# Degree totals for row blocks 4 to 7 partly accumulated ahead by DMA, per-block steps rescheduled, and the closing rows redistributed

A Trainium2 kernel in raw Bass, reviewed for correctness before it was run.

## The reference

~~~python
import numpy as np
import jax
import jax.numpy as jnp
def _softmax(x, axis=-1):
    return jax.nn.softmax(x, axis=axis)
def _gelu(x):
    return jax.nn.gelu(x, approximate=True)
def _silu(x):
    return jax.nn.silu(x)
def _sigmoid(x):
    return jax.nn.sigmoid(x)
def _layernorm(x, axis=-1, eps=1e-05):
    m = jnp.mean(x, axis=axis, keepdims=True)
    v = jnp.var(x, axis=axis, keepdims=True)
    return (x - m) / jnp.sqrt(v + eps)
def _scatter_add(tgt, idx, src, axis=0):
    return tgt.at[idx].add(src)
def _segment_sum(src, seg, n):
    return jax.ops.segment_sum(src, seg, n)
kernel_name = 'mk_adj_preln_d1_adj_r2_568cc6'
def setup_inputs(seed: int=0):
    np.random.seed(seed)
    _w = jnp.asarray
    def _rec_inputs():
        import jax
        import jax.numpy as jnp
        _gk = jax.random.key(seed)
        x = 7.22e-05 + 1 * jax.random.normal(jax.random.fold_in(_gk, 1), (4096, 256), jnp.float32)
        _a = jax.random.bernoulli(jax.random.fold_in(_gk, 2), 0.000488281, (4096, 4096))
        _a = jnp.logical_or(_a, jnp.eye(4096, dtype=bool))
        _af = _a.astype(jnp.float32)
        _af = _af * jax.random.uniform(jax.random.fold_in(_gk, 3), (4096, 4096), jnp.float32, 0.05, 1)
        adj = _af
        return (x, adj)
    x, adj = _rec_inputs()
    def _L0_gnn_setup():
        import jax, jax.numpy as jnp
        import numpy as np
        N = 8192
        F_IN = 256
        F_OUT = 256
        key = jax.random.key(seed)
        k = jax.random.split(key, 6)
        h = jax.random.normal(k[0], (N, F_IN), dtype=jnp.float32)
        adj = jax.random.uniform(k[1], (N, N), dtype=jnp.float32)
        W_neigh = jax.random.normal(k[2], (F_OUT, F_IN), dtype=jnp.float32) * (1.0 / np.sqrt(F_IN))
        b_neigh = jax.random.normal(k[3], (F_OUT,), dtype=jnp.float32) * 0.01
        W_self = jax.random.normal(k[4], (F_OUT, F_IN), dtype=jnp.float32) * (1.0 / np.sqrt(F_IN))
        b_self = jax.random.normal(k[5], (F_OUT,), dtype=jnp.float32) * 0.01
        return {'h': h, 'adj': adj, 'W_neigh': W_neigh, 'b_neigh': b_neigh, 'W_self': W_self, 'b_self': b_self}
    _L0_gnn_all = _L0_gnn_setup()
    _L0_gnn_in = {k: v for k, v in _L0_gnn_all.items() if k in ('W_neigh', 'b_neigh', 'W_self', 'b_self')}
    del _L0_gnn_all
    return {'x': x, 'adj': adj, 'L0_gnn_W_neigh': _L0_gnn_in['W_neigh'], 'L0_gnn_b_neigh': _L0_gnn_in['b_neigh'], 'L0_gnn_W_self': _L0_gnn_in['W_self'], 'L0_gnn_b_self': _L0_gnn_in['b_self']}
def reference(x, adj, L0_gnn_W_neigh, L0_gnn_b_neigh, L0_gnn_W_self, L0_gnn_b_self):
    import jax
    import jax.numpy as jnp
    def _L0_gnn_ref(h, adj, W_neigh, b_neigh, W_self, b_self):
        import jax, jax.numpy as jnp
        import numpy as np
        N = 8192
        F_IN = 256
        F_OUT = 256
        deg = jnp.sum(adj, axis=1, keepdims=True) + 1e-05
        adj_norm = adj / deg
        h_neigh = adj_norm @ h
        out = h_neigh @ W_neigh.T + b_neigh + h @ W_self.T + b_self
        return jax.nn.relu(out)
    h = jnp.maximum(_layernorm(x, axis=-1), 0.0)
    x = x + _L0_gnn_ref(h, adj, L0_gnn_W_neigh, L0_gnn_b_neigh, L0_gnn_W_self, L0_gnn_b_self)
    return x
_drawn_inputs = setup_inputs
def setup_inputs(seed=0):
    import zlib
    import numpy as np
    out = dict(_drawn_inputs(seed))
    spreads = {}
    factors = {'L0_gnn_b_neigh': 8.0, 'L0_gnn_b_self': 8.0}
    for name, (base, spread) in spreads.items():
        noise = np.random.default_rng([zlib.crc32(name.encode()), seed]).standard_normal(out[name].shape)
        drawn = base * np.exp(spread * noise) if base else spread * noise
        out[name] = jnp.asarray(drawn.astype(out[name].dtype))
    for name, factor in factors.items():
        out[name] = (out[name] * factor).astype(out[name].dtype)
    return out
~~~

## The kernel before

This version passed the check below.

~~~python
from contextlib import ExitStack
import concourse.bass as bass
from concourse import mybir
P = 128
ALU = mybir.AluOpType
ACT = mybir.ActivationFunctionType
AX = mybir.AxisListType
F32 = mybir.dt.float32
F32R = mybir.dt.float32r
LN_EPS = 1e-5
DEG_EPS = 1e-5
RAW = 6
RING = 4
UJ = 2
UI = 4
WARM = 9
def gnn_layer(nc, x, adj, wn, ws, bn, bs, out):
    _, T, F = x.shape
    Q, U, _, _, _ = adj.shape
    KC = F // P
    R = UI * P
    S = Q * U
    assert U * UJ == T and Q * UI == T and F == 2 * P and Q % 2 == 0 and Q == 8 and U == 16
    order = [(s % 2, s // 2) for s in range(2 * U - 4)] + [(q, u) for q in range(2) for u in range(U - 2, U)]
    order += [(s // U, s % U) for s in range(2 * U, S)]
    last_unit = [max(s for s in range(S) if order[s][0] == q) for q in range(Q)]
    PAIRS = T // 2
    by_dma = [(0, 0), (0, 1), (0, 3), (0, 5), (0, 7), (1, 0), (0, 9), (0, 11)] + [(1, u) for u in (1, 2, 4, 6, 8, 10)]
    dma_from = [5, 8, 11, 15, 18, 20, 22, 25, 27, 29, 31, 34, 37, 40]
    by_vector = [order[s] not in by_dma for s in range(S)]
    vector_added = [sum(by_vector[:s + 1]) for s in range(S)]
    first_added = [min(s for s in range(S) if order[s][0] == q and by_vector[s]) for q in range(Q)]
    own_at = [40, 57, 67, 77, 87, 97, 107, 123]
    weigh_at = [42, 59, 69, 79, 89, 99, 114, 130]
    square_at = [30, 49] + [o - 10 for o in own_at[2:]]
    moves = [2, 3] + [2] * (Q - 2)
    degrees_at = [w + 1 for w in weigh_at[:-1]]
    product_at = [31, 46, 61, 71] + [last_unit[q] + 3 for q in range(4, Q)]
    fold_at = [30, 33] + [last_unit[q] + 1 for q in range(2, Q - 1)]
    halves_at = [(32, 35), (48, 49)]
    flip_at = [37, 50, 55, 66] + [last_unit[q] + 2 for q in range(4, Q - 1)]
    runs_at = [38, 51, 64, 73] + [last_unit[q] + 4 for q in range(4, Q - 1)]
    norm_at = [0, 0, 1, 2] + [2 * p - 5 for p in range(4, PAIRS)]
    make_at = [0, 2, 3] + [2 * p - 2 for p in range(3, PAIRS - 1)] + [2 * PAIRS - 5]
    split_at = [0, 2, 3] + [2 * p - 1 for p in range(3, PAIRS - 1)] + [2 * PAIRS - 4]
    with ExitStack() as ctx:
        def sb(name, shape, dt=F32):
            return ctx.enter_context(nc.sbuf_tensor(name, shape, dt))
        def sem(name):
            return ctx.enter_context(nc.semaphore(name))
        x_sb = sb("x_sb", [P, T, F])
        h_hi = sb("h_hi", [P, T, F], F32R)
        h_lo = sb("h_lo", [P, T, F], F32R)
        adj_raw = sb("adj_raw", [P, RAW, UJ, R])
        adj_hi = sb("adj_hi", [P, RING, UJ, R], F32R)
        adj_lo = sb("adj_lo", [P, RING, UJ, R], F32R)
        shared = sb("shared", [P, 4, UI * F])
        h_row = shared[:, 0, :].rearrange("p (r a f) -> p r a f", r=2, a=2)
        own = shared[:, 1, :].rearrange("p (t f) -> p t f", t=UI)
        total_dma = shared[:, 2:4, :].rearrange("p q (a r) -> p q a r", a=UJ)
        w_hi = sb("w_hi", [P, KC, 2, F], F32R)
        w_lo = sb("w_lo", [P, KC, 2, F], F32R)
        p_hi = sb("p_hi", [P, KC, R], F32R)
        p_lo = sb("p_lo", [P, KC, R], F32R)
        ht = sb("ht", [P, 2, UI, KC, P], F32R)
        total = sb("total", [P, 2, UJ, R])
        sums = sb("sums", [P, 2, R])
        fold = sb("fold", [P, P])
        in_quarter = sb("in_quarter", [P, UI, 4])
        part = sb("part", [P, R // 32])
        picked = sb("picked", [P, UI, 4])
        b_sum = sb("b_sum", [P, 1, F])
        stats = sb("stats", [P, T, 6])
        mv = sb("mv", [P, T, 2])
        rstd = sb("rstd", [P, T])
        shift = sb("shift", [P, T])
        consts = sb("consts", [P, 3, 2])
        deg = sb("deg", [P, 3, UI])
        w_raw = own[:, :, :].rearrange("p (k w) f -> p k w f", w=2)
        b_raw = sums[:, 0, :].rearrange("p (b f) -> p b f", b=2)
        banks = ctx.enter_context(nc.psum_tensor("banks", [P, 8, 512], F32))
        s_x = [sem(f"x_pair_loaded{n}") for n in range(PAIRS)]
        s_x1 = sem("x_second_tile_loaded")
        s_w = sem("w_loaded")
        s_b = sem("b_loaded")
        s_raw = [sem(f"adj_raw_loaded{r}") for r in range(RAW)]
        s_h0 = sem("first_tiles_of_h_ready")
        s_warm = sem("warm_zeroed")
        s_var = sem("first_tiles_variances")
        s_first = sem("first_tiles_offsets")
        s_fold = sem("fold_step_done")
        s_quarter = sem("in_quarter_ready")
        s_flipped = sem("sums_flipped")
        s_part = sem("part_sums_ready")
        s_consts = sem("consts_ready")
        s_whi = sem("w_hi_ready")
        s_wlo = sem("w_lo_ready")
        s_bsum = sem("b_sum_ready")
        s_stats = sem("stats_done")
        s_mv = sem("mv_done")
        s_rstd = sem("rstd_step_done")
        s_minus = sem("minus_means_ready")
        s_norm = sem("norm_ready")
        s_h = sem("h_pair_ready")
        s_hhi = sem("h_hi_ready")
        s_hlo = sem("h_lo_ready")
        s_hi = sem("adj_hi_ready")
        s_lo = sem("adj_lo_ready")
        s_add = sem("unit_added")
        s_dadd = [sem(f"unit_added_by_dma{q}") for q in range(2)]
        s_used = sem("adj_unit_used")
        s_half = sem("first_feature_half_complete")
        s_phi = sem("p_hi_ready")
        s_plo = sem("p_lo_ready")
        s_square = sem("h_squares_turned")
        s_ht = sem("h_turned")
        s_own = sem("own_product_done")
        s_owned = sem("own_product_taken")
        s_ownb = sem("own_with_bias")
        s_folded = sem("total_folded")
        s_both = sem("dma_half_joined")
        s_sums = sem("degree_sums_joined")
        s_summed = sem("degrees_summed")
        s_deg = sem("degree_step_done")
        s_rdeg = sem("rdeg_ready")
        s_weighed = sem("weighed")
        s_joined = sem("rows_joined")
        s_relu = sem("relu_ready")
        s_final = sem("rows_final")
        s_last = sem("last_rows_joined")
        s_tail = [sem(f"last_rows_final{b}") for b in range(UI)]
        s_out = sem("out_stored")
        MAIN = [[0, 1], [2, 3]]
        SMALL = [4, 5]
        SUMMED = 7
        TAIL = [4, 5, 0, 1]
        block = ctx.enter_context(nc.Block())
        @block.sync
        def _(sp):
            def load_x(p):
                sp.dma_start(x_sb[:, 2 * p:2 * p + 2, :], x[:, 2 * p:2 * p + 2, :]).then_inc(s_x[p], 16)
            def load_unit(s):
                q, u = order[s]
                if s >= RAW:
                    old = s - RAW
                    if old == 0:
                        sp.wait_ge(s_used, 1)
                    else:
                        sp.wait_ge(s_hi, old)
                        sp.wait_ge(s_lo, old)
                    if by_vector[old]:
                        sp.wait_ge(s_add, vector_added[old])
                sp.dma_start(adj_raw[:, s % RAW, :, :], adj[q, u, :, :, :]).then_inc(s_raw[s % RAW], 16)
            def store_rows(q):
                rows = slice(q * UI, (q + 1) * UI)
                sp.wait_ge(s_final, q + 1)
                sp.dma_start(out[:, rows, :], x_sb[:, rows, :]).then_inc(s_out, 16)
            sp.dma_start(x_sb[:, 0, :], x[:, 0, :]).then_inc(s_x[0], 16)
            for s in range(S):
                load_unit(s)
                if s in (2, 3, 4):
                    load_x(s)
                if s >= 7 and s % 2 == 1 and (s + 3) // 2 < PAIRS:
                    load_x((s + 3) // 2)
                if s == 9:
                    sp.dma_start(w_raw[:, :, 0, :], wn).then_inc(s_w, 16)
                if s == 11:
                    sp.dma_start(w_raw[:, :, 1, :], ws).then_inc(s_w, 16)
                if s == 13:
                    sp.dma_start(b_raw[:, 0, :], bn.broadcast_to([P, F])).then_inc(s_b, 16)
                    sp.dma_start(b_raw[:, 1, :], bs.broadcast_to([P, F])).then_inc(s_b, 16)
                for q in range(Q - 1):
                    if s == weigh_at[q] + 12:
                        store_rows(q)
            for b in (3, 0, 1):
                row = slice((Q - 1) * UI + b, (Q - 1) * UI + b + 1)
                sp.wait_ge(s_tail[b], 1)
                sp.dma_start(out[:, row, :], x_sb[:, row, :]).then_inc(s_out, 16)
            sp.wait_ge(s_out, 16 * (Q - 1 + UI))
        @block.gpsimd
        def _(pool):
            def norm(p):
                cols = slice(2 * p, 2 * p + 2)
                pool.wait_ge(s_mv, p + 2)
                nc.gpsimd.tensor_tensor(rstd[:, cols], mv[:, cols, 1], consts[:, 0, :], ALU.add).then_inc(s_rstd, 1)
                pool.wait_ge(s_rstd, 2 * p)
                nc.gpsimd.tensor_tensor(rstd[:, cols], rstd[:, cols], consts[:, 1, :], ALU.pow).then_inc(s_rstd, 1)
                nc.gpsimd.tensor_tensor(shift[:, cols], mv[:, cols, 0], consts[:, 2, :], ALU.mult).then_inc(s_minus, 1)
                pool.wait_ge(s_rstd, 2 * p + 1)
                pool.wait_ge(s_minus, p - 1)
                nc.gpsimd.tensor_tensor(shift[:, cols], shift[:, cols], rstd[:, cols], ALU.mult).then_inc(s_norm, 1)
            def add_unit(n):
                q, u = by_dma[n]
                prior = sum(by_dma[m][0] == q for m in range(n))
                pool.wait_ge(s_used, dma_from[n])
                if prior >= 1:
                    pool.wait_ge(s_dadd[q], 16 * prior)
                    pool.dma_start(total_dma[:, q, :, :], adj[q, u, :, :, :], accum_op=ALU.add).then_inc(s_dadd[q], 16)
                else:
                    pool.dma_start(total_dma[:, q, :, :], adj[q, u, :, :, :]).then_inc(s_dadd[q], 16)
            def make_fold(part):
                if part == 0:
                    nc.gpsimd.memset(fold[:, :], 0.0).then_inc(s_fold, 1)
                for n in range(4 * part, 4 + 3 * part):
                    pool.wait_ge(s_fold, n + 1)
                    nc.gpsimd.affine_select(out=fold[:, :], in_=fold[:, :], compare_op=ALU.not_equal, fill=1.0,
                                            base=32 * n - 96, pattern=[[-1, P]], channel_multiplier=1).then_inc(s_fold, 1)
            def add_bias(q):
                pool.wait_ge(s_owned, q + 1)
                if q == 0:
                    pool.wait_ge(s_bsum, 1)
                nc.gpsimd.tensor_tensor(own[:, :, :], own[:, :, :], b_sum[:, :, :].broadcast_to([P, UI, F]), ALU.add) \
                  .then_inc(s_ownb, 1)
            def add_x(q):
                rows = slice(q * UI, (q + 1) * UI)
                pool.wait_ge(s_relu, q + 1)
                nc.gpsimd.tensor_tensor(x_sb[:, rows, :], x_sb[:, rows, :], own[:, :, :], ALU.add).then_inc(s_final, 1)
            for n, value in enumerate((LN_EPS, -0.5, -1.0)):
                nc.gpsimd.memset(consts[:, n, :], value).then_inc(s_consts, 1)
            make_fold(0)
            pool.wait_ge(s_consts, 3)
            for n, cols in enumerate((slice(0, 1), slice(1, 2), slice(2, 4))):
                pool.wait_ge(s_var, n + 1)
                nc.gpsimd.tensor_tensor(rstd[:, cols], rstd[:, cols], consts[:, 1, 0:cols.stop - cols.start], ALU.pow) \
                  .then_inc(s_rstd, 1)
                if n == 0:
                    make_fold(1)
            for s in range(S):
                for p in range(2, PAIRS):
                    if s == norm_at[p]:
                        norm(p)
                for n in range(len(by_dma)):
                    if s == dma_from[n] + 3:
                        add_unit(n)
                for q in range(Q):
                    if s == own_at[q] + 5 and q < Q - 1:
                        add_bias(q)
                    if s == weigh_at[q] + 7 and q < Q - 1:
                        add_x(q)
            add_bias(Q - 1)
            for t in range(2):
                row = (Q - 1) * UI + t
                pool.wait_ge(s_relu, Q + t)
                nc.gpsimd.tensor_tensor(x_sb[:, row, :], x_sb[:, row, :], own[:, t, :], ALU.add).then_inc(s_tail[t], 1)
        @block.scalar
        def _(act):
            def split_unit(s):
                act.wait_ge(s_raw[s % RAW], 16 * (s // RAW + 1))
                if s >= RING:
                    act.wait_ge(s_used, s - RING + 1)
                nc.scalar.activation(adj_hi[:, s % RING, :, :], adj_raw[:, s % RAW, :, :], ACT.Copy).then_inc(s_hi, 1)
            def normalise(t, slot):
                return nc.scalar.activation(slot, x_sb[:, t, :], ACT.Relu, bias=shift[:, t:t + 1], scale=rstd[:, t:t + 1])
            def make_h(p):
                if p == 1:
                    act.wait_ge(s_first, 3)
                else:
                    act.wait_ge(s_norm, p - 1)
                    act.wait_ge(s_hlo, p - 1)
                    if p == 2:
                        act.wait_ge(s_used, 1)
                normalise(2 * p, h_row[:, p % 2, 0, :])
                normalise(2 * p + 1, h_row[:, p % 2, 1, :]).then_inc(s_h, 1)
            def make_first_h():
                for a in range(2):
                    act.wait_ge(s_first, a + 1)
                    normalise(a, h_row[:, 0, a, :]).then_inc(s_h0, 1)
            def split_h(p):
                act.wait_ge(*((s_h0, 2) if p == 0 else (s_h, p)))
                nc.scalar.activation(h_hi[:, 2 * p:2 * p + 2, :], h_row[:, p % 2, :, :], ACT.Copy).then_inc(s_hhi, 1)
            def move_squares(q, n):
                act.wait_ge(s_square, 4 * q + 4)
                if q >= 1:
                    act.wait_ge(s_own, 2 * q)
                low = 1 if q == 0 else 3
                rows = slice(32 * (n // 4), 32 * (n // 4) + 32)
                feats = slice(32 * (n % 4), 32 * (n % 4) + 32)
                nc.scalar.activation(ht[feats, :, :, :, rows].rearrange("p l t k r -> p l (t k) r"),
                                     shared[rows, 0:low + 1:low, :].rearrange("p l (n f) -> p l n f", f=P)[:, :, :, feats],
                                     ACT.Copy).then_inc(s_ht, 1)
            def take_own(q):
                act.wait_ge(s_own, 2 * q + 2)
                if q >= 1:
                    act.wait_ge(s_final, q)
                nc.scalar.activation(own[:, 0:2, :], banks[:, SMALL[0], :].rearrange("p (t f) -> p t f", t=2), ACT.Copy)
                nc.scalar.activation(own[:, 2:4, :], banks[:, SMALL[1], :].rearrange("p (t f) -> p t f", t=2), ACT.Copy) \
                  .then_inc(s_owned, 1)
            def product_high(q):
                if q >= 1:
                    act.wait_ge(s_weighed, 2 * q)
                for k in range(KC):
                    if k == 0:
                        act.wait_ge(s_half, q + 1)
                    else:
                        act.wait_ge(s_used, last_unit[q] + 1)
                    nc.scalar.activation(p_hi[:, k, :], banks[:, MAIN[q % 2][k], :], ACT.Copy).then_inc(s_phi, 1)
            def relu(q):
                act.wait_ge(s_joined, q + 1)
                nc.scalar.activation(own[:, :, :], own[:, :, :], ACT.Relu).then_inc(s_relu, 1)
            act.wait_ge(s_consts, 1)
            nc.scalar.dma_start(x_sb[:, 1, :], x[:, 1, :]).then_inc(s_x1, 16)
            nc.scalar.dma_start(x_sb[:, 2:4, :], x[:, 2:4, :]).then_inc(s_x[1], 16)
            make_first_h()
            split_h(0)
            for s in range(1, S):
                split_unit(s)
                for p in range(1, PAIRS):
                    if s == make_at[p]:
                        make_h(p)
                    if s == split_at[p]:
                        split_h(p)
                if s == 28:
                    act.wait_ge(s_w, 32)
                    nc.scalar.activation(w_hi[:, :, :, :], w_raw[:, :, :, :], ACT.Copy).then_inc(s_whi, 1)
                for q in range(Q):
                    for n in range(16):
                        if s == square_at[q] + 2 + n // moves[q]:
                            move_squares(q, n)
                    if s == own_at[q] + 4:
                        take_own(q)
                    if s == product_at[q]:
                        product_high(q)
                    if s == weigh_at[q] + 6:
                        relu(q)
            product_high(Q - 1)
            for t in range(2):
                act.wait_ge(s_last, t + 1)
                nc.scalar.activation(own[:, t, :], own[:, t, :], ACT.Relu).then_inc(s_relu, 1)
            act.wait_ge(s_tail[2], 1)
            row = slice((Q - 1) * UI + 2, (Q - 1) * UI + 3)
            nc.scalar.dma_start(out[:, row, :], x_sb[:, row, :]).then_inc(s_out, 16)
        @block.vector
        def _(dve):
            def statistics(tiles, need):
                for t in tiles:
                    last = nc.vector.bn_stats(stats[:, t, :], x_sb[:, t, :])
                last.then_inc(s_stats, 1)
                dve.wait_ge(s_stats, need)
                for t in tiles:
                    last = nc.vector.bn_aggr(mv[:, t, :], stats[:, t, :])
                last.then_inc(s_mv, 1)
            def pair_statistics(p):
                dve.wait_ge(s_x[p], 16)
                statistics((2 * p, 2 * p + 1), p + 2)
            def first_variances(cols, n):
                dve.wait_ge(s_mv, n)
                nc.vector.tensor_scalar(rstd[:, cols], mv[:, cols, 1], LN_EPS, None, ALU.add).then_inc(s_var, 1)
            def first_offsets(cols, n):
                dve.wait_ge(s_rstd, n)
                nc.vector.scalar_tensor_tensor(out=shift[:, cols], in0=mv[:, cols, 0], scalar=-1.0, in1=rstd[:, cols],
                                               op0=ALU.mult, op1=ALU.mult).then_inc(s_first, 1)
            def split_h(p):
                dve.wait_ge(s_hhi, p + 1)
                nc.vector.tensor_tensor(h_lo[:, 2 * p:2 * p + 2, :], h_row[:, p % 2, :, :],
                                        h_hi[:, 2 * p:2 * p + 2, :].bitcast(F32), ALU.subtract).then_inc(s_hlo, 1)
            def split_unit(s):
                r = s % RING
                dve.wait_ge(s_hi, s)
                if s >= RING:
                    dve.wait_ge(s_used, s - RING + 1)
                nc.vector.tensor_tensor(adj_lo[:, r, :, :], adj_raw[:, s % RAW, :, :], adj_hi[:, r, :, :].bitcast(F32),
                                        ALU.subtract).then_inc(s_lo, 1)
            def add_unit(s):
                q, u = order[s]
                if s == first_added[q]:
                    if q >= 2:
                        dve.wait_ge(s_folded, q - 1)
                    nc.vector.tensor_copy(total[:, q % 2, :, :], adj_raw[:, s % RAW, :, :]).then_inc(s_add, 1)
                else:
                    dve.wait_ge(s_add, vector_added[s] - 1)
                    nc.vector.tensor_tensor(total[:, q % 2, :, :], total[:, q % 2, :, :], adj_raw[:, s % RAW, :, :],
                                            ALU.add).then_inc(s_add, 1)
            def fold_sums(q):
                dve.wait_ge(s_add, vector_added[last_unit[q]])
                if q == 0:
                    dve.wait_ge(s_bsum, 1)
                if q >= 2:
                    dve.wait_ge(s_flipped, q - 1)
                nc.vector.tensor_tensor(sums[:, q % 2, :], total[:, q % 2, 0, :], total[:, q % 2, 1, :], ALU.add) \
                  .then_inc(s_folded, 1)
            def join_half(q, a):
                dve.wait_ge(s_dadd[q], 16 * sum(b == q for b, _ in by_dma))
                if a == 0:
                    dve.wait_ge(s_folded, q + 1)
                else:
                    dve.wait_ge(s_both, 2 * q + 1)
                nc.vector.tensor_tensor(sums[:, q % 2, :], sums[:, q % 2, :], total_dma[:, q, a, :], ALU.add) \
                  .then_inc(s_both, 1)
            def flip_sums(q):
                if q < 2:
                    dve.wait_ge(s_both, 2 * q + 2)
                else:
                    dve.wait_ge(s_folded, q + 1)
                if q >= 1:
                    dve.wait_ge(s_part, q)
                nc.vector.transpose(total_dma[:, 0, 0, :], sums[:, q % 2, :]).then_inc(s_flipped, 1)
            def sum_runs(q):
                dve.wait_ge(s_flipped, q + 1)
                if q >= 1:
                    dve.wait_ge(s_summed, q)
                nc.vector.tensor_reduce(part[:, :], total_dma[:, 0, 0, :].rearrange("p (c s) -> p c s", s=32), AX.X, ALU.add) \
                  .then_inc(s_part, 1)
            def turn_squares(q, part):
                if part == 0:
                    if q == 0:
                        dve.wait_ge(s_hhi, PAIRS)
                        dve.wait_ge(s_hlo, PAIRS)
                    else:
                        dve.wait_ge(s_ht, 16 * q)
                elif q == 0:
                    dve.wait_ge(s_wlo, 1)
                elif q == 1:
                    dve.wait_ge(s_both, 4)
                source = (h_hi, h_lo)[part]
                place = 0 if part == 0 else 1 if q == 0 else 3
                for n in range(2):
                    tiles = slice(q * UI + 2 * n, q * UI + 2 * n + 2)
                    nc.vector.transpose(shared[:, place, n * 2 * F:(n + 1) * 2 * F],
                                        source[:, tiles, :].bitcast(F32).rearrange("p t f -> p (t f)")).then_inc(s_square, 1)
            def product_low(q):
                for k in range(KC):
                    dve.wait_ge(s_phi, 2 * q + k + 1)
                    nc.vector.tensor_tensor(p_lo[:, k, :], banks[:, MAIN[q % 2][k], :], p_hi[:, k, :].bitcast(F32),
                                            ALU.subtract).then_inc(s_plo, 1)
            def degrees(q):
                dve.wait_ge(s_summed, q + 1)
                if q == 0:
                    dve.wait_ge(s_quarter, 5)
                nc.vector.tensor_tensor(picked[:, :, :], banks[:, SUMMED, 0:R // 32].rearrange("p (t n) -> p t n", n=4),
                                        in_quarter[:, :, :], ALU.mult).then_inc(s_deg, 1)
                dve.wait_ge(s_deg, 3 * q + 1)
                nc.vector.tensor_reduce(deg[:, 2, :], picked[:, :, :], AX.X, ALU.add).then_inc(s_deg, 1)
                dve.wait_ge(s_deg, 3 * q + 2)
                nc.vector.tensor_scalar(deg[:, 0, :], deg[:, 2, :], DEG_EPS, None, ALU.add).then_inc(s_deg, 1)
                dve.wait_ge(s_deg, 3 * q + 3)
                nc.vector.reciprocal(deg[:, 1, :], deg[:, 0, :]).then_inc(s_rdeg, 1)
            def join_rows(q):
                dve.wait_ge(s_weighed, 2 * q + 2)
                dve.wait_ge(s_ownb, q + 1)
                dve.wait_ge(s_rdeg, q + 1)
                for t in range(UI):
                    last = nc.vector.scalar_tensor_tensor(
                        out=own[:, t, :], in0=banks[:, SMALL[t // 2], (t % 2) * F:(t % 2 + 1) * F],
                        scalar=deg[:, 1, t:t + 1], in1=own[:, t, :], op0=ALU.mult, op1=ALU.add)
                last.then_inc(s_joined, 1)
            nc.vector.memset(p_hi[:, 0, :].bitcast(F32), 0.0).then_inc(s_warm, 1)
            nc.vector.memset(in_quarter[:, :, :], 0.0).then_inc(s_quarter, 1)
            dve.wait_ge(s_quarter, 1)
            for n in range(4):
                nc.vector.memset(in_quarter[32 * n:32 * n + 32, :, n], 1.0).then_inc(s_quarter, 1)
            dve.wait_ge(s_x[0], 16)
            statistics((0,), 1)
            first_variances(slice(0, 1), 1)
            dve.wait_ge(s_x1, 16)
            statistics((1,), 2)
            first_variances(slice(1, 2), 2)
            first_offsets(slice(0, 1), 1)
            first_offsets(slice(1, 2), 2)
            pair_statistics(1)
            first_variances(slice(2, 4), 3)
            split_h(0)
            first_offsets(slice(2, 4), 3)
            split_unit(1)
            pair_statistics(2)
            split_unit(2)
            split_h(1)
            pair_statistics(3)
            for s in range(3, S):
                if s < T and (s % 2 == 0 and s < T - 2 or s == T - 3):
                    split_h(order[s][1])
                split_unit(s)
                for p in range(4, PAIRS):
                    if s == norm_at[p]:
                        pair_statistics(p)
                if by_vector[s]:
                    add_unit(s)
                if s == 29:
                    dve.wait_ge(s_whi, 1)
                    nc.vector.tensor_tensor(w_lo[:, :, :, :], w_raw[:, :, :, :], w_hi[:, :, :, :].bitcast(F32),
                                            ALU.subtract).then_inc(s_wlo, 1)
                    dve.wait_ge(s_b, 32)
                    nc.vector.tensor_tensor(b_sum[:, 0, :], b_raw[:, 0, :], b_raw[:, 1, :], ALU.add).then_inc(s_bsum, 1)
                for q in range(Q):
                    if s == square_at[q]:
                        turn_squares(q, 0)
                    if s == square_at[q] + 1:
                        turn_squares(q, 1)
                    if s == product_at[q]:
                        product_low(q)
                for q in range(Q - 1):
                    if s == fold_at[q]:
                        fold_sums(q)
                    for a in range(2):
                        if q < 2 and s == halves_at[q][a]:
                            join_half(q, a)
                    if s == flip_at[q]:
                        flip_sums(q)
                    if s == runs_at[q]:
                        sum_runs(q)
                for q in range(Q):
                    if s == weigh_at[q] + 4:
                        degrees(q)
                    if s == weigh_at[q] + 5:
                        join_rows(q)
            fold_sums(Q - 1)
            flip_sums(Q - 1)
            sum_runs(Q - 1)
            degrees(Q - 1)
            product_low(Q - 1)
            dve.wait_ge(s_ownb, Q)
            dve.wait_ge(s_rdeg, Q)
            for t in range(UI):
                dve.wait_ge(s_weighed, 2 * (Q - 1) + t + 1)
                nc.vector.scalar_tensor_tensor(out=own[:, t, :], in0=banks[:, TAIL[t], 0:F], scalar=deg[:, 1, t:t + 1],
                                               in1=own[:, t, :], op0=ALU.mult, op1=ALU.add).then_inc(s_last, 1)
            for t in range(2, UI):
                row = (Q - 1) * UI + t
                dve.wait_ge(s_last, t + 1)
                nc.vector.scalar_tensor_tensor(out=x_sb[:, row, :], in0=own[:, t, :], scalar=0.0, in1=x_sb[:, row, :],
                                               op0=ALU.max, op1=ALU.add).then_inc(s_tail[t], 1)
        @block.tensor
        def _(pe):
            def first_unit():
                for a in range(UJ):
                    pe.wait_ge(s_raw[0], 16)
                    pe.wait_ge(s_h0, a + 1)
                    for k in range(KC):
                        done = nc.tensor.matmul(banks[:, MAIN[0][k], :], h_row[:, 0, a, k * P:(k + 1) * P],
                                                adj_raw[:, 0, a, :], start=(a == 0), stop=False)
                done.then_inc(s_used, 1)
            def add_unit(s):
                q, u = order[s]
                r = s % RING
                if u == 0 and q >= 2:
                    pe.wait_ge(s_plo, 2 * (q - 1))
                for stage, (m, part) in enumerate(((h_hi, adj_hi), (h_lo, adj_hi), (h_hi, adj_lo))):
                    if stage == 0:
                        pe.wait_ge(s_hi, s)
                        if s < T:
                            pe.wait_ge(s_hhi, u + 1)
                    elif stage == 1:
                        if s < T:
                            pe.wait_ge(s_hlo, u + 1)
                    else:
                        pe.wait_ge(s_lo, s)
                    for k in range(KC):
                        for a in range(UJ):
                            j = UJ * u + a
                            done = nc.tensor.matmul(banks[:, MAIN[q % 2][k], :], m[:, j, k * P:(k + 1) * P], part[:, r, a, :],
                                                    start=(j == 0 and stage == 0), stop=False)
                done.then_inc(s_used, 1)
            def close_block(s):
                q, u = order[s]
                r = s % RING
                if s < T:
                    pe.wait_ge(s_hlo, u + 1)
                pe.wait_ge(s_lo, s)
                for k in range(KC):
                    bank = banks[:, MAIN[q % 2][k], :]
                    feats = slice(k * P, (k + 1) * P)
                    for a in range(UJ):
                        j = UJ * u + a
                        nc.tensor.matmul(bank, h_hi[:, j, feats], adj_hi[:, r, a, :], start=False, stop=False)
                        nc.tensor.matmul(bank, h_lo[:, j, feats], adj_hi[:, r, a, :], start=False, stop=False)
                        done = nc.tensor.matmul(bank, h_hi[:, j, feats], adj_lo[:, r, a, :], start=False, stop=(a == UJ - 1))
                    if k == 0:
                        done.then_inc(s_half, 1)
                done.then_inc(s_used, 1)
            def close_last(k):
                bank = banks[:, MAIN[(Q - 1) % 2][k], :]
                feats = slice(k * P, (k + 1) * P)
                for s in (S - 2, S - 1):
                    pe.wait_ge(s_lo, s)
                    for a in range(UJ):
                        j = UJ * order[s][1] + a
                        last = s == S - 1 and a == UJ - 1
                        nc.tensor.matmul(bank, h_hi[:, j, feats], adj_hi[:, s % RING, a, :], start=False, stop=False)
                        nc.tensor.matmul(bank, h_lo[:, j, feats], adj_hi[:, s % RING, a, :], start=False, stop=False)
                        done = nc.tensor.matmul(bank, h_hi[:, j, feats], adj_lo[:, s % RING, a, :], start=False, stop=last)
                if k == 0:
                    done.then_inc(s_half, 1)
                else:
                    done.then_inc(s_used, 2)
            def own_product(q):
                pe.wait_ge(s_ht, 16 * q + 16)
                if q == 0:
                    pe.wait_ge(s_wlo, 1)
                else:
                    pe.wait_ge(s_joined, q)
                for t in range(UI):
                    for k in range(KC):
                        for n, (part, w) in enumerate(((0, w_hi), (0, w_lo), (1, w_hi))):
                            last = nc.tensor.matmul(banks[:, SMALL[t // 2], (t % 2) * F:(t % 2 + 1) * F], ht[:, part, t, k, :],
                                                    w[:, k, 1, :], start=(k == 0 and n == 0), stop=(k == KC - 1 and n == 2))
                    if t % 2 == 1:
                        last.then_inc(s_own, 1)
            def sum_degrees(q):
                pe.wait_ge(s_part, q + 1)
                if q == 0:
                    pe.wait_ge(s_fold, 8)
                else:
                    pe.wait_ge(s_deg, 3 * q)
                nc.tensor.matmul(banks[:, SUMMED, 0:R // 32], fold[:, :], part[:, :], start=True, stop=True) \
                  .then_inc(s_summed, 1)
            def weigh(q):
                pe.wait_ge(s_plo, 2 * q + 2)
                pe.wait_ge(s_owned, q + 1)
                for t in range(UI):
                    cols = slice(t * P, (t + 1) * P)
                    for k in range(KC):
                        for n, (m, w) in enumerate(((p_hi, w_hi), (p_hi, w_lo), (p_lo, w_hi))):
                            last = nc.tensor.matmul(banks[:, SMALL[t // 2], (t % 2) * F:(t % 2 + 1) * F], m[:, k, cols],
                                                    w[:, k, 0, :], start=(k == 0 and n == 0), stop=(k == KC - 1 and n == 2))
                    if t % 2 == 1:
                        last.then_inc(s_weighed, 1)
            def weigh_last():
                pe.wait_ge(s_owned, Q)
                for k in range(KC):
                    pe.wait_ge(s_plo, 2 * (Q - 1) + k + 1)
                    for t in range(UI):
                        cols = slice(t * P, (t + 1) * P)
                        for n, (m, w) in enumerate(((p_hi, w_hi), (p_hi, w_lo), (p_lo, w_hi))):
                            last = nc.tensor.matmul(banks[:, TAIL[t], 0:F], m[:, k, cols], w[:, k, 0, :],
                                                    start=(k == 0 and n == 0), stop=(k == KC - 1 and n == 2))
                        if k == KC - 1:
                            last.then_inc(s_weighed, 1)
            pe.wait_ge(s_warm, 1)
            for _ in range(WARM):
                nc.tensor.matmul(banks[:, SMALL[0], :], p_hi[:, 0, 0:P], p_hi[:, 0, :], start=True, stop=True)
            first_unit()
            for s in range(1, S - 2):
                if s in last_unit:
                    close_block(s)
                else:
                    add_unit(s)
                for q in range(Q):
                    if s == own_at[q]:
                        own_product(q)
                    if s == weigh_at[q]:
                        weigh(q)
                    if q < Q - 1 and s == degrees_at[q]:
                        sum_degrees(q)
            close_last(0)
            sum_degrees(Q - 1)
            close_last(1)
            weigh_last()
def kernel(x, adj, L0_gnn_W_neigh, L0_gnn_b_neigh, L0_gnn_W_self, L0_gnn_b_self):
    import numpy as np
    import concourse.bacc as bacc
    from concourse.bass_utils import run_bass_kernel_spmd
    x, adj, wn, bn, ws, bs = (np.asarray(a) for a in (
        x, adj, L0_gnn_W_neigh, L0_gnn_b_neigh, L0_gnn_W_self, L0_gnn_b_self))
    N, F = x.shape
    T, Q, U = N // P, N // (UI * P), N // (UJ * P)
    def turned_weights(w):
        return w.T.reshape(F // P, P, F).transpose(1, 0, 2)
    arrays = {
        "x_in": x.reshape(T, P, F).transpose(1, 0, 2),
        "adj_in": adj.reshape(Q, UI * P, U, UJ, P).transpose(0, 2, 4, 3, 1),
        "w_neigh": turned_weights(wn),
        "w_self": turned_weights(ws),
        "b_neigh": bn.reshape(1, F),
        "b_self": bs.reshape(1, F),
    }
    arrays = {name: np.ascontiguousarray(a) for name, a in arrays.items()}
    nc = bacc.Bacc("TRN2", target_bir_lowering=False, num_devices=1)
    args = [nc.dram_tensor(name, a.shape, mybir.dt.from_np(a.dtype), kind="ExternalInput").ap()
            for name, a in arrays.items()]
    args.append(nc.dram_tensor("rows_out", (P, T, F), F32, kind="ExternalOutput").ap())
    gnn_layer(nc, *args)
    result = run_bass_kernel_spmd(nc, [arrays], core_ids=[0])
    rows = result.results[0]["rows_out"]
    return np.ascontiguousarray(rows.transpose(1, 0, 2)).reshape(N, F)
~~~

## The change

The first four adjacency units of row blocks 4 to 7 no longer cost a Vector add each. The GpSimd queue copies one unit and accumulates three more straight into `total` while the previous block is still running, and Vector joins at the fifth unit. With that time freed, the own-product, weighing, square-turning, product, flip and run-sum steps move to new unit numbers. At the end Vector finishes three of the four last row tiles itself, leaving one to ScalarE and GpSimd.

~~~diff
--- before.py
+++ after.py
@@ -26,21 +26,23 @@
     last_unit = [max(s for s in range(S) if order[s][0] == q) for q in range(Q)]
     PAIRS = T // 2
     by_dma = [(0, 0), (0, 1), (0, 3), (0, 5), (0, 7), (1, 0), (0, 9), (0, 11)] + [(1, u) for u in (1, 2, 4, 6, 8, 10)]
     dma_from = [5, 8, 11, 15, 18, 20, 22, 25, 27, 29, 31, 34, 37, 40]
-    by_vector = [order[s] not in by_dma for s in range(S)]
+    pre = {q: [(q, u) for u in range(4)] for q in range(4, Q)}
+    pre_from = [(16 * (q - 1) + d, q, n) for q in pre for n, d in enumerate((2, 6, 10, 13))]
+    by_vector = [order[s] not in by_dma and order[s] not in pre.get(order[s][0], []) for s in range(S)]
     vector_added = [sum(by_vector[:s + 1]) for s in range(S)]
     first_added = [min(s for s in range(S) if order[s][0] == q and by_vector[s]) for q in range(Q)]
-    own_at = [40, 57, 67, 77, 87, 97, 107, 123]
-    weigh_at = [42, 59, 69, 79, 89, 99, 114, 130]
-    square_at = [30, 49] + [o - 10 for o in own_at[2:]]
+    own_at = [40, 56, 68, 79, 89, 98, 108, 123]
+    weigh_at = [44, 60, 72, 83, 93, 102, 114, 130]
+    square_at = [30, 48] + [o - 10 for o in own_at[2:]]
     moves = [2, 3] + [2] * (Q - 2)
     degrees_at = [w + 1 for w in weigh_at[:-1]]
-    product_at = [31, 46, 61, 71] + [last_unit[q] + 3 for q in range(4, Q)]
+    product_at = [31, 46, 62, 74, 85] + [last_unit[q] + 3 for q in range(5, Q)]
     fold_at = [30, 33] + [last_unit[q] + 1 for q in range(2, Q - 1)]
-    halves_at = [(32, 35), (48, 49)]
-    flip_at = [37, 50, 55, 66] + [last_unit[q] + 2 for q in range(4, Q - 1)]
-    runs_at = [38, 51, 64, 73] + [last_unit[q] + 4 for q in range(4, Q - 1)]
+    halves_at = [(32, 35), (47, 48)]
+    flip_at = [37, 51, 55, 66] + [last_unit[q] + 2 for q in range(4, Q - 1)]
+    runs_at = [38, 52, 65, 77, 88] + [last_unit[q] + 4 for q in range(5, Q - 1)]
     norm_at = [0, 0, 1, 2] + [2 * p - 5 for p in range(4, PAIRS)]
     make_at = [0, 2, 3] + [2 * p - 2 for p in range(3, PAIRS - 1)] + [2 * PAIRS - 5]
     split_at = [0, 2, 3] + [2 * p - 1 for p in range(3, PAIRS - 1)] + [2 * PAIRS - 4]
     with ExitStack() as ctx:
@@ -107,8 +109,9 @@
         s_hi = sem("adj_hi_ready")
         s_lo = sem("adj_lo_ready")
         s_add = sem("unit_added")
         s_dadd = [sem(f"unit_added_by_dma{q}") for q in range(2)]
+        s_pre = [sem(f"first_units_added_by_dma{b}") for b in range(2)]
         s_used = sem("adj_unit_used")
         s_half = sem("first_feature_half_complete")
         s_phi = sem("p_hi_ready")
         s_plo = sem("p_lo_ready")
@@ -171,9 +174,9 @@
                     sp.dma_start(b_raw[:, 1, :], bs.broadcast_to([P, F])).then_inc(s_b, 16)
                 for q in range(Q - 1):
                     if s == weigh_at[q] + 12:
                         store_rows(q)
-            for b in (3, 0, 1):
+            for b in (0, 1, 3):
                 row = slice((Q - 1) * UI + b, (Q - 1) * UI + b + 1)
                 sp.wait_ge(s_tail[b], 1)
                 sp.dma_start(out[:, row, :], x_sb[:, row, :]).then_inc(s_out, 16)
             sp.wait_ge(s_out, 16 * (Q - 1 + UI))
@@ -197,8 +200,16 @@
                     pool.wait_ge(s_dadd[q], 16 * prior)
                     pool.dma_start(total_dma[:, q, :, :], adj[q, u, :, :, :], accum_op=ALU.add).then_inc(s_dadd[q], 16)
                 else:
                     pool.dma_start(total_dma[:, q, :, :], adj[q, u, :, :, :]).then_inc(s_dadd[q], 16)
+            def add_ahead(at, q, n):
+                pool.wait_ge(s_used, at)
+                if n == 0:
+                    pool.wait_ge(s_folded, q - 1)
+                    pool.dma_start(total[:, q % 2, :, :], adj[q, n, :, :, :]).then_inc(s_pre[q % 2], 16)
+                else:
+                    pool.wait_ge(s_pre[q % 2], 64 * (q // 2 - 2) + 16 * n)
+                    pool.dma_start(total[:, q % 2, :, :], adj[q, n, :, :, :], accum_op=ALU.add).then_inc(s_pre[q % 2], 16)
             def make_fold(part):
                 if part == 0:
                     nc.gpsimd.memset(fold[:, :], 0.0).then_inc(s_fold, 1)
                 for n in range(4 * part, 4 + 3 * part):
@@ -231,18 +242,20 @@
                         norm(p)
                 for n in range(len(by_dma)):
                     if s == dma_from[n] + 3:
                         add_unit(n)
+                for at, q, n in pre_from:
+                    if s == at + 2:
+                        add_ahead(at, q, n)
                 for q in range(Q):
                     if s == own_at[q] + 5 and q < Q - 1:
                         add_bias(q)
                     if s == weigh_at[q] + 7 and q < Q - 1:
                         add_x(q)
             add_bias(Q - 1)
-            for t in range(2):
-                row = (Q - 1) * UI + t
-                pool.wait_ge(s_relu, Q + t)
-                nc.gpsimd.tensor_tensor(x_sb[:, row, :], x_sb[:, row, :], own[:, t, :], ALU.add).then_inc(s_tail[t], 1)
+            row = (Q - 1) * UI
+            pool.wait_ge(s_relu, Q)
+            nc.gpsimd.tensor_tensor(x_sb[:, row, :], x_sb[:, row, :], own[:, 0, :], ALU.add).then_inc(s_tail[0], 1)
         @block.scalar
         def _(act):
             def split_unit(s):
                 act.wait_ge(s_raw[s % RAW], 16 * (s // RAW + 1))
@@ -315,18 +328,17 @@
                 for q in range(Q):
                     for n in range(16):
                         if s == square_at[q] + 2 + n // moves[q]:
                             move_squares(q, n)
-                    if s == own_at[q] + 4:
+                    if s == min(own_at[q] + 3, S - 1):
                         take_own(q)
                     if s == product_at[q]:
                         product_high(q)
                     if s == weigh_at[q] + 6:
                         relu(q)
             product_high(Q - 1)
-            for t in range(2):
-                act.wait_ge(s_last, t + 1)
-                nc.scalar.activation(own[:, t, :], own[:, t, :], ACT.Relu).then_inc(s_relu, 1)
+            act.wait_ge(s_last, 1)
+            nc.scalar.activation(own[:, 0, :], own[:, 0, :], ACT.Relu).then_inc(s_relu, 1)
             act.wait_ge(s_tail[2], 1)
             row = slice((Q - 1) * UI + 2, (Q - 1) * UI + 3)
             nc.scalar.dma_start(out[:, row, :], x_sb[:, row, :]).then_inc(s_out, 16)
         @block.vector
@@ -361,9 +373,13 @@
                 nc.vector.tensor_tensor(adj_lo[:, r, :, :], adj_raw[:, s % RAW, :, :], adj_hi[:, r, :, :].bitcast(F32),
                                         ALU.subtract).then_inc(s_lo, 1)
             def add_unit(s):
                 q, u = order[s]
-                if s == first_added[q]:
+                if s == first_added[q] and q in pre:
+                    dve.wait_ge(s_pre[q % 2], 64 * (q // 2 - 1))
+                    nc.vector.tensor_tensor(total[:, q % 2, :, :], total[:, q % 2, :, :], adj_raw[:, s % RAW, :, :],
+                                            ALU.add).then_inc(s_add, 1)
+                elif s == first_added[q]:
                     if q >= 2:
                         dve.wait_ge(s_folded, q - 1)
                     nc.vector.tensor_copy(total[:, q % 2, :, :], adj_raw[:, s % RAW, :, :]).then_inc(s_add, 1)
                 else:
@@ -512,9 +528,9 @@
             for t in range(UI):
                 dve.wait_ge(s_weighed, 2 * (Q - 1) + t + 1)
                 nc.vector.scalar_tensor_tensor(out=own[:, t, :], in0=banks[:, TAIL[t], 0:F], scalar=deg[:, 1, t:t + 1],
                                                in1=own[:, t, :], op0=ALU.mult, op1=ALU.add).then_inc(s_last, 1)
-            for t in range(2, UI):
+            for t in range(1, UI):
                 row = (Q - 1) * UI + t
                 dve.wait_ge(s_last, t + 1)
                 nc.vector.scalar_tensor_tensor(out=x_sb[:, row, :], in0=own[:, t, :], scalar=0.0, in1=x_sb[:, row, :],
                                                op0=ALU.max, op1=ALU.add).then_inc(s_tail[t], 1)
~~~

## The check

The check is the build for the chip, then a run in the instruction-level simulator with its race detector on. The run must end, and the outputs must be finite and agree with the reference within bounds. The ways it can end:

A. it passes
B. a data race: two accesses to the same memory (SBUF, PSUM or DRAM) that nothing orders, a PSUM bank conflict among them
C. a semaphore race: a wait that different increments can meet, or an increment or clear that is not ordered with a wait and can change what the wait sees
D. deadlock or hang: instructions wait on each other for ever, whether the build finds the cycle, the simulator stops, or the run times out
E. NaN or inf turns up in an output or on the way
F. wrong values: finite, but they differ from the reference by more than the check allows
G. a read of memory that was never written or still holds another tile's data, or an access out of bounds
H. the build refuses the kernel: no space, an operand or instruction that the hardware rules do not allow, or a check of the builder such as low-precision accumulation
I. the chip stops the program with an error

## The review, before the run

Sizes: Q=8, U=16, S=128, `last_unit`=[29,31,47,63,79,95,111,127]. "PE 98" means that engine's step 98.

**`total` written by DMA (new, riskiest).**
- Blocks q and q-2 share `total[:, q % 2]`. The plain DMA (n=0) follows `pool.wait_ge(s_folded, q - 1)`. `fold_sums(q-2)` is the (q-1)th fold, so the waits 3, 4, 5, 6 name folds 2, 3, 4, 5. Each fold has itself waited for that slot's last Vector add.
- `s_pre[b]`: blocks 4 and 5 take it from 0 to 64, blocks 6 and 7 from 64 to 128. Pool waits `64*(q//2-2)+16*n`: 16/32/48, then 80/96/112. Vector waits `64*(q//2-1)`: 64, then 128. Only one DMA per semaphore is ever in flight.
- Block 6's first increment follows fold 4, which follows Vector's wait for 64, so that wait cannot be met by a later increment.
- The accumulating DMAs never meet unwritten bytes, since n=0 is a plain copy.

**`s_add` and `adj_raw` reuse.** `by_vector`, `vector_added` and `first_added` (16q+4) are all recomputed with `pre`. Skipped units still hold their raw slot through `s_hi` and `s_lo`. The next add waits `vector_added[s] - 1`, which the new first add supplies.

**Deadlock: do the DMAs arrive?** The fourth DMA sits at Pool 63, 79, 95, 111; Vector needs it at 68, 84, 100, 116. Earlier Pool waits reach back no further than ACT 59, 71, 92 and 108. At Pool 79 the DMA precedes `add_x(2)`. No cycle.

**Deadlock: the new schedule, tightest places.**
- `own_product(5)` at PE 98 needs `join_rows(4)` at DVE 98. That step runs `product_low(5)` first, needing `product_high(5)` at ACT 98, which needs PE 93 and 95. Nothing there depends on PE 98's own product.
- `turn_squares(5,0)` at DVE 88 needs `s_ht` 80, finished at ACT 88; those moves need DVE 80 and PE 79.
- Moves for block 5 start at ACT 90 and need `own_product(4)` at PE 89, which needs ACT 88 and DVE 88.
- `take_own` runs at ACT 43,59,71,82,92,101,111,126. `add_x(q-1)` is at Pool 51,67,79,90,100,109,121 and `relu(q-1)` at ACT 50,66,78,89,99,108,120, always earlier.
- `weigh` at PE 44,60,72,83,93,102,114 follows each `take_own`. `product_high(1)` at ACT 46 waits for PE 44.
- Stores at SP 56,72,84,95,105,114,126 all fall inside the loop. Each needs work below the units already loaded.

**Reused buffers.**
- `total_dma[:, 0, 0, :]`: flips 37,51,55,66,81,97,113 alternate with runs 38,52,65,77,88,99,115. The `s_part` and `s_flipped` waits agree.
- `part`: runs 2, 3, 4 at 65, 77, 88 wait for PE 61, 73, 84.
- `shared` place 3: `join_half(1,1)` moved to DVE 48, before `turn_squares(1,1)` at 49, which waits `s_both` 4.
- `sums`: each fold waits for the flip two blocks back, which is earlier in program order.
- `ht`: moves wait `s_own` 2q.

**PSUM.** Units 64, 80, 96, 112 wait `s_plo` 6, 8, 10, 12; `product_low` runs at 62, 74, 85, 98. SMALL is guarded by `s_joined`, `s_owned` and `s_weighed`, bank 7 by `s_deg` and `s_summed`.

**Tail.** `s_relu` reaches 8 once and Pool waits for `Q`. Vector raises `s_tail[1..3]`, Pool raises `s_tail[0]`. `own[:, 0, :]` passes Vector, ACT, Pool; Vector does not touch it again. Stores are 7+3+1=11, matching `16 * (Q - 1 + UI)`.

**Build and numerics.** No new SBUF, two more semaphores, and the same fp32 accumulating-DMA form the old kernel used. The order of the degree sum does not change.

The place deserving least trust is the reuse of `total` and `s_pre` between blocks 4 and 6 and between 5 and 7. Its counts close.

A 90%, B 3%, C 2%, D 3%, E 0.3%, F 0.7%, G 0.4%, H 0.5%, I 0.1%.

Forecast: A

## The result

The version passed the check. It also gave the right result on a Trainium2 chip.

## An earlier try

An earlier version of this change deadlocked:

~~~text
DeadlockException: Deadlock detected!
simulate(): machine quiescent with 44 timeline(s) still parked — deadlock:
  core 0 I-1124: parked on SemWait { wait: SyncWait { sync_type: semaphore, id: 168, ant_name: Some("rows_joined"), wait_mode: sem_ge_imm, wait_value: Some(1), wait_reg: None }, receive_overhead_ns: 8 }
  core 0 I-1126: parked on DeviceAcquire { device: Engine { engine: Activation, component: WAIT_STAGE }, role: OTHER, parts: DeviceParts { mask: 65535, mode: 0 } }
  core 0 I-2184: parked on SemWait { wait: SyncWait { sync_type: semaphore, id: 162, ant_name: Some("dma_half_joined"), wait_mode: sem_ge_imm, wait_value: Some(4), wait_reg: None }, receive_overhead_ns: 7 }
  core 0 I-2185: parked on DeviceAcquire { device: Engine { engine: DVE, component: WAIT_STAGE }, role: OTHER, parts: DeviceParts { mask: 65535, mode: 0 } }
  core 0 I-2187: parked on DeviceAcquire { device: Engine { engine: DVE, component: WAIT_STAGE }, role: OTHER, parts: DeviceParts { mask: 65535, mode: 0 } }
  core 0 I-264: parked on SemWait { wait: SyncWait { sync_type: semaphore, id: 146, ant_name: Some("adj_lo_ready"), wait_mode: sem_ge_imm, wait_value: Some(50), wait_reg: None }, receive_overhead_ns: 0 }
[cut]
~~~

From that version to this one:

~~~diff
--- before.py
+++ after.py
@@ -39,9 +39,9 @@
     degrees_at = [w + 1 for w in weigh_at[:-1]]
     product_at = [31, 46, 62, 74, 85] + [last_unit[q] + 3 for q in range(5, Q)]
     fold_at = [30, 33] + [last_unit[q] + 1 for q in range(2, Q - 1)]
-    halves_at = [(32, 35), (48, 49)]
-    flip_at = [37, 50, 55, 66] + [last_unit[q] + 2 for q in range(4, Q - 1)]
-    runs_at = [38, 51, 65, 77, 88] + [last_unit[q] + 4 for q in range(5, Q - 1)]
+    halves_at = [(32, 35), (47, 48)]
+    flip_at = [37, 51, 55, 66] + [last_unit[q] + 2 for q in range(4, Q - 1)]
+    runs_at = [38, 52, 65, 77, 88] + [last_unit[q] + 4 for q in range(5, Q - 1)]
     norm_at = [0, 0, 1, 2] + [2 * p - 5 for p in range(4, PAIRS)]
     make_at = [0, 2, 3] + [2 * p - 2 for p in range(3, PAIRS - 1)] + [2 * PAIRS - 5]
     split_at = [0, 2, 3] + [2 * p - 1 for p in range(3, PAIRS - 1)] + [2 * PAIRS - 4]
~~~

## Which parts matter

Each of these was run through the same check:

- the change without its part at lines 201 to 235 (from `def make_fold(part):`) of the kernel before: deadlocked ("DeadlockException: Deadlock detected! / simulate(): machine quiescent with 52 timeline(s) still parked — deadlock: /   core 0 I-1252: parked on SemWait { wait: SyncWait { sync_type: semaphore, id: 156, ant_name: Some("h_squares_turned"), wait_mode: sem_ge_imm, wait_value: Some(16), wait_reg: None }, receive_overhead_ns: 4 }")
- the change without its part at lines 241 to 244 (from `for t in range(2):`) of the kernel before: deadlocked ("DeadlockException: Deadlock detected! / simulate(): machine quiescent with 6 timeline(s) still parked — deadlock: /   core 0 I-5080: parked on DeviceAcquire { device: Engine { engine: Pool, component: WAIT_STAGE }, role: OTHER, parts: DeviceParts { mask: 65535, mode: 0 } }")
- the change without its part at lines 319 to 328 (from `if s == own_at[q] + 4:`) of the kernel before: failed with a data race ("RaceCondition: Single-core race (core 0) / READ(shared) without proper synchronization with prior op WRITE(shared) which is Activation instruction #347, but this READ is only synchronized with Activation instructions through #345. / Prior Instruction I-1765 : ACT Activation wait:S[last_rows_joined]>=2 out=[dt.float32@shared_set+1280:[[4096, 128], [1, 256]]] in=[dt.float32@shared_set+1280:[[4096, 128], [1, 256]], 0, 1, 0] func=ActivationFunctionType.Relu  update:S[relu_ready]++1")

## Why

**The schedule, where the earlier try stopped.** On Vector, one loop step runs the `turn_squares` calls first and the `join_half` calls later. `turn_squares(1, 1)` runs at `square_at[1] + 1` and waits `dve.wait_ge(s_both, 4)`. Place 3 of `shared`, which it overwrites, is the same memory as `total_dma[:, 1, :, :]`, so the wait protects `join_half`'s reads.

This change sets `square_at[1]` to 48, so that wait stands at Vector step 49. The fourth increment of `s_both` comes from `join_half(1, 1)`. In the earlier try `halves_at` was `[(32, 35), (48, 49)]`, so the holder stood in the same step 49, behind the waiter on the same queue. Vector waited for its own later instruction with the count at 3.

The print fits: one wait is parked on "dma_half_joined" with "wait_value: Some(4)". `flip_sums(1)` waits for the same value, but it stood at step 50, behind the stopped step.

The other lines are consequences. `relu(0)` at ScalarE step 50 wants "rows_joined" 1, which `join_rows(0)` raises late in Vector step 49. "adj_lo_ready" 50 needs Vector step 50.

Now `halves_at` ends in (47, 48), and both joins stand ahead of step 49. The kernel before was safe because its `square_at[1]` was 49, which put the wait at step 50. The repair also moved `flip_at[1]` and `runs_at[1]` by one; whether that was needed was not run.

**The units added ahead.** The first DMA into a slot follows `pool.wait_ge(s_folded, q - 1)`, the fold of block q-2, which used the same slot. Each accumulate then waits `64 * (q // 2 - 2) + 16 * n`, so one DMA per slot is in flight. Vector's first add waits `64 * (q // 2 - 1)`: 64 for blocks 4 and 5, 128 for 6 and 7.

Block 6 cannot raise the count early. Its first DMA waits for fold 4, and fold 4 stands behind Vector's wait for 64.

Leaving out the GpSimd part shows how much hangs on this. `first_added[4]` is 68, so Vector stops there with no producer for `s_pre`. `turn_squares(3, 0)` stands at Vector step 69 and never runs. ScalarE's `move_squares(3, 0)` at step 71 waits for `s_square` 16, which is the parked "h_squares_turned" in the print. Dropping one accumulate wait would leave two DMAs into `total` unordered. The `s_folded` wait has a second path beside it: `s_used` at 50 for block 4 already needs Vector's `split_unit(49)`, which stands behind fold 2. Neither wait was dropped in a run.

**Arrival in time.** The fourth DMA stands at GpSimd steps 63, 79, 95 and 111. Vector needs it at 68, 84, 100 and 116. Earlier GpSimd waits name ScalarE steps 59, 71, 92 and 108 at the latest, so no cycle closes.

**The tail.** Three engines had to change together.
- ScalarE now raises `s_relu` once after the loop, to 8. With the old GpSimd loop, `pool.wait_ge(s_relu, Q + t)` asks for 9 at t=1, which nothing supplies. That run deadlocked with an instruction parked on the Pool wait stage.
- Vector now finishes tile 1 by reading `own[:, 1, :]` after `s_last` reaches 2. With the old ScalarE part, a Relu writes that tile after the same wait. The race report names offset 1280, which is 1024 for `own` plus 256 for tile 1. The reader is cut from the print; by the code it is Vector.

**Not settled.** No run isolates each new number in `own_at`, `weigh_at`, `product_at` or `runs_at`, nor the move of `take_own` to `own_at[q] + 3`: the run that restored the old value failed at the tail. The degree sum stayed within bounds; by what margin is not shown.

## On a chip

A simulator pass explores one timing. The Trainium skill's page "DMA: Bandwidth & Descriptors" says that an accumulating DMA reads its destination and writes it back later with nothing holding the bytes, so the protection of `total` on silicon rests on the code's waits, `s_pre` and `s_folded` among them. The right result on a Trainium2 chip agrees with them, but does not show every timing.

## The review in hindsight

The forecast was right. The step that decided it is "`join_half(1,1)` moved to DVE 48, before `turn_squares(1,1)` at 49, which waits `s_both` 4". That is the exact pair that deadlocked the earlier try, where the join stood one step later, and the review compared both positions with the wait between them.

Two remarks on emphasis remain. That line sits under reused buffers and not under deadlock. The least trust went to `total` and `s_pre`, although a margin of one step, where calls inside a step have a fixed order, was thinner.

Of the tiles in `own`, the tail paragraph names one: "`own[:, 0, :]` passes Vector, ACT, Pool". It leaves unsaid that ScalarE no longer writes `own[:, 1, :]`, which Vector now reads. The run without the ScalarE part raced there. The new ScalarE lines, with the loop over `t` gone, close it.

## What to carry to other kernels

When a hand-placed schedule moves a step, list every wait inside it and find the call that supplies the last increment; if both are on one engine, the supplier must come first in code order, down to the order of calls within one loop step. When work on a buffer moves from one engine to another, change the old owner, the new owner and every count that named the old increments together. A reduced number of increments can leave an old wait unmet, and an old owner left in place can race with the new one.
